# A change to a kernel

A Trainium2 kernel in raw Bass. Each change is traced through the code before it is run; then its result is given, and at the end why.

## The inputs

From the reference program:

~~~python
kernel_name = 'mk_conv_seq_d4_conv_nhwc512_r4_6b8c22'
~~~

The reference program's inputs, by name, type and shape:

~~~text
x: float32 [8, 16, 16, 128]
L0_conv_gn_gamma: float32 [128]
L0_conv_gn_beta: float32 [128]
L0_conv_wq: float32 [128, 128]
L0_conv_bq: float32 [128]
L0_conv_wk: float32 [128, 128]
L0_conv_bk: float32 [128]
L0_conv_wv: float32 [128, 128]
L0_conv_bv: float32 [128]
L1_conv_Wq: float32 [128, 16]
L1_conv_bq: float32 [16]
L1_conv_Wk: float32 [128, 16]
L1_conv_bk: float32 [16]
L1_conv_Wv: float32 [128, 128]
L1_conv_bv: float32 [128]
L1_conv_gamma: float32 [1]
L2_conv_Wb: float32 [128, 16]
L2_conv_Wc: float32 [128, 16]
L2_conv_Wd: float32 [128, 128]
L2_conv_gamma: float32 [1]
L3_conv_w_q: float32 [128, 128]
L3_conv_b_q: float32 [128]
L3_conv_w_k: float32 [128, 128]
L3_conv_b_k: float32 [128]
L3_conv_w_v: float32 [128, 128]
L3_conv_b_v: float32 [128]
L3_conv_w_o: float32 [128, 128]
L3_conv_b_o: float32 [128]
~~~

## The kernel

This version passes the check below. Parts that the changes do not touch are left out, as marked.

~~~python
import numpy as np
import concourse.bass as bass
from concourse import mybir
from contextlib import ExitStack
IMAGES, SIDE, C = 8, 16, 128
TOK = SIDE * SIDE
TILES = TOK // 128
GROUPS = 16
GN_EPS = 1e-3
DQK = C // 8
HEADS, DH = 8, 16
PSIDE = SIDE // 2
PTOK = PSIDE * PSIDE
HKEY = PTOK // HEADS
KEYS = HKEY * HEADS
STRIPS, STRIP = 4, 32
HALVES = HEADS // STRIPS
HTOK = TOK // HEADS
PAIRS = HEADS // 2
BANKS = 8
MASK_ROWS = STRIP // SIDE + 1
HALF = IMAGES // 2
BIG = float(2 ** 100)
def constants():
    n = np.full(PSIDE, 3.0)
    n[-1] = 2.0
    f = {"ident": np.eye(128), "group_avg": np.kron(np.eye(GROUPS), np.full((C // GROUPS,) * 2, 0.5 * GROUPS / C)),
         "inv_count": np.broadcast_to((1.0 / np.outer(n, n)).reshape(1, PTOK), (128, PTOK))}
    left, right = np.zeros((128, 128)), np.zeros((128, TILES * STRIP))
    rows = np.kron(np.eye(STRIP // SIDE), np.ones((1, SIDE)))
    left[:MASK_ROWS - 1], left[MASK_ROWS - 1] = np.tile(rows, STRIPS), 1.0
    right[:MASK_ROWS - 1], right[MASK_ROWS - 1] = np.tile(rows, TILES) * BIG, -BIG
    b = {"mask_left": left, "mask_right": right}
    return {k: v.astype(np.float32) for k, v in f.items()}, {k: v.astype(np.float32) for k, v in b.items()}
def arrange(i):
    def column(v):
        out = np.zeros((128, 1), np.float32)
        out[:v.shape[0], 0] = v
        return out
    def everywhere(v):
        return np.broadcast_to(v.reshape(1, -1), (128, v.size))
    def strips(w):
        out = np.zeros((w.shape[0], HEADS, STRIP), np.float32)
        out[:, :, 0:DH] = w.reshape(-1, HEADS, DH)
        return out.reshape(w.shape[0], HALVES * 128)
    def pair(k, v):
        both = np.stack([k.reshape(-1, HEADS, DH), v.reshape(-1, HEADS, DH)], axis=2)
        return np.repeat(both[:, :, None], STRIPS, axis=2)
    def halves(w):
        both = w.reshape(HALVES, 128 // HALVES, C).transpose(1, 0, 2).reshape(128 // HALVES, HALVES * C)
        return np.concatenate([both, both], axis=0)
    def strip(w):
        return np.concatenate([w, np.zeros((w.shape[0], STRIP - w.shape[1]), np.float32)], axis=1)
    bq3 = strips(i["L3_conv_b_q"].reshape(1, C)).reshape(HALVES, 128)
    bkv3 = pair(i["L3_conv_b_k"], i["L3_conv_b_v"]).reshape(HEADS, 128).T
    return [
        {"w0q": i["L0_conv_wq"], "w0k": i["L0_conv_wk"], "w0v": i["L0_conv_wv"],
         "gn_gamma": column(i["L0_conv_gn_gamma"]), "gn_beta": column(i["L0_conv_gn_beta"]),
         "bq0": column(i["L0_conv_bq"]), "bk0": column(i["L0_conv_bk"]), "bv0": column(i["L0_conv_bv"]),
         "bq1": column(i["L1_conv_bq"]), "bk1": column(i["L1_conv_bk"]), "bv1": column(i["L1_conv_bv"]),
         "gamma1": everywhere(i["L1_conv_gamma"]), "gamma2": everywhere(i["L2_conv_gamma"]), "bq3": bq3.T},
        {"w1q": strip(i["L1_conv_Wq"]), "w1k": strip(i["L1_conv_Wk"]), "w1v": i["L1_conv_Wv"],
         "w2q": strip(i["L2_conv_Wb"]), "w2k": strip(i["L2_conv_Wc"]), "w2v": i["L2_conv_Wd"]},
        {"w3q": strips(i["L3_conv_w_q"]), "w3o": halves(i["L3_conv_w_o"]), "bo3": everywhere(i["L3_conv_b_o"]), "bkv3": bkv3,
         "w3kv": pair(i["L3_conv_w_k"], i["L3_conv_w_v"]).reshape(128, HEADS * 128)},
    ]
def build(nc, x, packs, out):
    f32, bf16 = mybir.dt.float32, mybir.dt.bfloat16
    ALU, ACT, AX = mybir.AluOpType, mybir.ActivationFunctionType, mybir.AxisListType
# ... lines 70 to 72 left out
    with ctx:
        def sb(name, shape, dt=f32):
            return ctx.enter_context(nc.sbuf_tensor(name, shape, dt))
        def sem(name):
            return ctx.enter_context(nc.semaphore(name))
        CONST_F, CONST_B, W0, W12, W3 = range(5)
        packed = [sb(f"packed{n}", [128, ap.shape[1]], bf16 if n == CONST_B else f32) for n, (ap, _) in enumerate(packs)]
        part = {name: packed[n][:, a:b] for n, (_, where) in enumerate(packs) for name, (a, b) in where.items()}
        ident, group_avg, inv_count = part["ident"], part["group_avg"], part["inv_count"]
        mask_l, mask_r = part["mask_left"][0:MASK_ROWS, :], part["mask_right"][0:MASK_ROWS, :]
        x_all = sb("x_all", [128, IMAGES, TILES, C])
        x_in = [x_all[:, g] for g in range(IMAGES)]
        xT = [sb(f"xT{g}", [128, TOK]) for g in range(IMAGES)]
        qT = [sb(f"qT{g}", [128, 2, TOK]) for g in range(IMAGES)]
        v = [sb(f"v{g}", [128, TILES, C]) for g in range(IMAGES)]
        prob = [sb(f"prob{g}", [128, TILES, 512]) for g in range(IMAGES)]
        probT = [sb(f"probT{g}", [128, TILES, 512]) for g in range(IMAGES)]
        negmax = [sb(f"negmax{g}", [128, TILES, HEADS]) for g in range(IMAGES)]
        total = [sb(f"total{g}", [128, TILES]) for g in range(IMAGES)]
        inv = [sb(f"inv{g}", [128, TILES, HEADS]) for g in range(IMAGES)]
# ... lines 93 to 99 left out
        kv = [sb(f"kv{i}", [128, 2 * HEADS * KEYS]) for i in range(IMAGES // 2)]
        vdiag = [sb(f"vdiag{i}", [128, 2 * HEADS, 2, DH]) for i in range(IMAGES // 2)]
        windows = [probT[g][:, 1, 0:TOK].rearrange("p (t q) -> p t q", t=TILES) for g in range(IMAGES)]
        poolW = [prob[g][:, 0, 0:SIDE * PSIDE].rearrange("p (h w) -> p h w", w=PSIDE) for g in range(IMAGES)]
        q3 = [qT[g][:, :, :].rearrange("p a n -> p (a n)").rearrange("p (j a n) -> p j a n", j=HEADS, a=HALVES) for g in range(IMAGES)]
        prob3 = [prob[g][:, :, :].rearrange("p a n -> p (a n)").rearrange("p (i r m) -> p i r m", i=HEADS, r=TILES) for g in range(IMAGES)]
        oT, y = [sb(f"oT{g}", [128, HALVES, HEADS // TILES, HTOK]) for g in range(IMAGES)], x_in
        bank = [ctx.enter_context(nc.psum_tensor(f"bank{b}", [128, 512], f32)) for b in range(BANKS)]
        steps = [("norm", 0, 0), ("qk", 0, 4), ("v", 0, 3), ("scores", 0, 3), ("scale", 0, 2), ("probT", 0, 3), ("o", 0, 6)]
        steps += [("qk", 1, 1), ("v", 1, 1), ("scores", 1, 2), ("turn", 1, 2), ("o", 1, 2)]
        steps += [("qk", 2, 1), ("v", 2, 1), ("scores", 2, 3), ("scale", 2, 2), ("probT", 2, 2), ("o", 2, 2)]
        steps += [("pool", 3, 1), ("kv", 3, 3), ("q", 3, 3), ("vd", 3, 1), ("scores3", 3, 1), ("soft3", 3, 2), ("share3", 3, 2),
                  ("probT3", 3, 3), ("pv", 3, 1), ("y", 3, 2)]
        due, start = [], 0
        for n, (kind, layer, distance) in enumerate(steps):
            start += distance
            for g in range(IMAGES):
                if kind not in ("kv", "vd", "scores3", "y") and (kind, layer) not in (("qk", 1), ("qk", 2)):
                    due.append((start + g, -n, kind, layer, g))
                elif g % 2:
                    due.append((start + g, -n, kind, layer, g - 1))
        sequence = [task[2:] for task in sorted(due)]
        sequence.insert(sequence.index(("qk", 1, 0)), ("setup", 1, 0))
        sequence.insert(sequence.index(("qk", 0, 1)), ("group var", 0, HALF))
        order = [("xT", 0, 0), ("xT", 0, 2)]
        order += [("xT", 0, 4), ("group mean", 0, 0), ("xT", 0, 6), ("group var", 0, 0)]
        order += [("group mean", 0, HALF)]
        parts_of = {"kv": ("kv0", "kv1"), "scores3": tuple(f"scores{r}" for r in range(STRIPS)), "probT3": ("probT0", "probT1"),
                    "y": ("y0", "y1"), "norm": (), "scale": (), "turn": (), "pool": (), "setup": (), "soft3": (), "share3": ()}
        for step, layer, g in sequence:
            order += [(kind, layer, g) for kind in parts_of.get(step, (step,))]
        place = {tile: n for n, tile in enumerate(order)}
        filled = [sem(f"filled{b}") for b in range(BANKS)]
        drained = [sem(f"drained{b}") for b in range(BANKS)]
        def psum(kind, layer, g=0):
            return bank[place[kind, layer, g] % BANKS]
        def filled_by(kind, layer, g=0):
            return filled[place[kind, layer, g] % BANKS], 1
        def drained_by(kind, layer, g=0):
            return drained[place[kind, layer, g] % BANKS], 1
        def count(kind, layer, g=0):
            return place[kind, layer, g] // BANKS + 1
        def wait_filled(eng, kind, layer, g=0):
            eng.wait_ge(filled[place[kind, layer, g] % BANKS], count(kind, layer, g))
        def wait_drained(eng, kind, layer, g=0):
            eng.wait_ge(drained[place[kind, layer, g] % BANKS], count(kind, layer, g))
        def view(ap, n):
            return ap.rearrange("p (n f) -> p n f", n=n)
# ... lines 148 to 150 left out
        s_warm, s_half, s_zero = sem("warm_up_set"), sem("half_set"), sem("zeros_set")
        s_gated, s_bias = sem("gates_applied"), sem("biases_scaled")
        s_norm, s_moments, s_rstd, s_factors, s_normed = (sem(n) for n in (
            "norm_step", "channel_moments", "inverse_deviations", "norm_factors", "x_normed"))
        s_windows, s_turn = sem("windows_cleared"), sem("window_step")
        s_max, s_inv, s_scaled0, s_scaled1 = (sem(n) for n in ("max_ready", "inv_ready", "prob0_scaled", "prob1_scaled"))
        s_pool = sem("pool_step")
        s_max3, s_exp3, s_inv3, s_share3 = (sem(n) for n in (
            "max3_ready", "exp3_ready", "inv3_step", "prob3_scaled"))
        def nth(step, layer, g):
            return [(s, l, n) for s, l, n in sequence if s == step].index((step, layer, g)) + 1
        def keys_of(layer):
            return STRIP if layer == 1 else TOK
        def strip_bank(g, r):
            return f"scores{r}", 3, g - g % 2
        POOL_STEPS, TURN_STEPS = 5, 3
        block = ctx.enter_context(nc.Block())
        @block.sync
        def _(sp):
            for g in range(0, IMAGES, 4):
                sp.dma_start(x_all[:, g:g + 2], x_v[:, g:g + 2]).then_inc(s_x[g], 16)
            sp.dma_start(packed[W0][:, :], packs[W0][0]).then_inc(s_packed[W0], 16)
            for g in range(IMAGES):
                for t in range(TILES):
                    wait_drained(sp, f"y{t}", 3, g - g % 2)
                sp.dma_start(out_v[g], y[g][:, :, :]).then_inc(s_y, 16)
            sp.wait_ge(s_y, 16 * IMAGES)
        @block.gpsimd
        def _(pool):
            nc.gpsimd.memset(neg_half[:, :], -0.5).then_inc(s_half, 1)
            pool.wait_ge(s_half, 1)
            for n in range(2):
                wait_drained(pool, "group var", 0, n * HALF)
                at = slice(n * HALF, (n + 1) * HALF)
                nc.gpsimd.tensor_tensor(var_gn[:, at], var_gn[:, at], neg_half[:, :], ALU.pow).then_inc(s_rstd, 1)
            pool.wait_ge(s_packed[W12], 16)
            pool.wait_ge(s_packed[W0], 16)
            for w, gate in (("w1v", "gamma1"), ("w2v", "gamma2")):
                nc.gpsimd.tensor_scalar(part[w], part[w], part[gate], None, ALU.mult).then_inc(s_gated, 1)
            for g in range(IMAGES):
                nc.gpsimd.memset(windows[g], 0.0).then_inc(s_windows, 1)
            for step, layer, g in sequence:
                if step == "scale":
                    pool.wait_ge(s_inv, nth("scale", layer, g))
                    p = prob[g][:, 1, 0:keys_of(layer)]
                    nc.gpsimd.tensor_tensor(p, p, inv[g][:, 1, 0:1].broadcast_to([128, keys_of(layer)]), ALU.mult)\
                        .then_inc(s_scaled1, 1)
                if step == "setup":
                    for i in range(IMAGES // 2):
                        nc.gpsimd.memset(vdiag[i][:, :, :, :], 0.0).then_inc(s_zero, 1)
                if step == "share3":
                    pool.wait_ge(s_inv3, 2 * (g + 1))
                    for t in range(TILES):
                        p = view(prob[g][:, t, :], HEADS)
                        nc.gpsimd.tensor_tensor(p, p, inv[g][:, t, :].unsqueeze(2).broadcast_to([128, HEADS, KEYS]), ALU.mult)\
                            .then_inc(s_share3, 1)
                if step == "pool":
                    wait_drained(pool, "o", 2, g)
                    xi = xT[g][:, :].rearrange("p (h w) -> p h w", w=SIDE)
                    w, p = poolW[g], poolT[g // 2][:, g % 2, :, :]
                    first = g * POOL_STEPS
                    nc.gpsimd.tensor_tensor(w[:, :, :], xi[:, :, 0::2], xi[:, :, 1::2], ALU.add).then_inc(s_pool, 1)
                    pool.wait_ge(s_pool, first + 1)
                    nc.gpsimd.tensor_tensor(w[:, :, 0:PSIDE - 1], w[:, :, 0:PSIDE - 1], xi[:, :, 2::2], ALU.add)\
                        .then_inc(s_pool, 1)
                    pool.wait_ge(s_pool, first + 2)
                    nc.gpsimd.tensor_tensor(p, w[:, 0::2, :], w[:, 1::2, :], ALU.add).then_inc(s_pool, 1)
                    pool.wait_ge(s_pool, first + 3)
                    nc.gpsimd.tensor_tensor(p[:, 0:PSIDE - 1, :], p[:, 0:PSIDE - 1, :], w[:, 2::2, :], ALU.add).then_inc(s_pool, 1)
                    pool.wait_ge(s_pool, first + 4)
                    nc.gpsimd.tensor_tensor(p, p, view(inv_count, PSIDE), ALU.mult).then_inc(s_pool, 1)
        @block.scalar
        def _(act):
# ... lines 224 to 229 left out
            def normalise(g):
                act.wait_ge(s_factors, 2 * (g // HALF + 1))
                raw = view(psum("xT", 0, g - g % 2)[:, :], 2)[:, g % 2, :] if g < HALF else xT[g][:, :]
                nc.scalar.activation(xT[g][:, :], raw, ACT.Identity, bias=shift_gn[:, g:g + 1], scale=scale_gn[:, g:g + 1])\
                    .then_inc(*(drained_by("xT", 0, g - 1) if g < HALF and g % 2 else (s_normed, 1)))
            def values(layer, g):
                wait_filled(act, "v", layer, g)
                nc.scalar.activation(v[g][:, :, :], view(psum("v", layer, g)[:, 0:TOK], TILES), ACT.Copy)\
                    .then_inc(*drained_by("v", layer, g))
            def queries_keys(layer, g):
                wait_filled(act, "qk", layer, g)
                for n in range(2 * 2):
                    to, ps = qT[g + n // 2][0:DQK, n % 2, :], psum("qk", layer, g)[STRIP * n:STRIP * n + DQK, 0:TOK]
                    if layer == 1:
                        last = nc.scalar.activation(to, ps, ACT.Relu, bias=part[("bq1", "bk1")[n % 2]][0:DQK])
                    else:
                        last = nc.scalar.activation(to, ps, ACT.Copy)
                last.then_inc(*drained_by("qk", layer, g))
            def exponentials(layer, g):
                keys = keys_of(layer)
                act.wait_ge(s_max, nth("scores", layer, g))
                for t in range(TILES):
                    last = nc.scalar.activation(prob[g][:, t, 0:keys], psum("scores", layer, g)[:, keys * t:keys * t + keys],
                                                ACT.Exp, bias=negmax[g][:, t, 0:1], accum_out=total[g][:, t:t + 1])
                last.then_inc(*drained_by("scores", layer, g))
            def queries3(g):
                wait_filled(act, "q", 3, g)
# ... lines 257 to 260 left out
            def values3(g):
                wait_filled(act, "vd", 3, g)
                ps = psum("vd", 3, g)[:, 0:2 * PAIRS * STRIP].rearrange("p (i e) -> p i e", e=STRIP)
                vd = vdiag[g // 2][:, :, :, :].rearrange("p (i two) c e -> p i two c e", two=2)
                for c2 in range(2):
                    for odd in range(2):
                        last = nc.scalar.activation(vd[KEYS * c2:KEYS * c2 + KEYS, :, odd, c2, :],
                                                    ps[KEYS * odd:KEYS * odd + KEYS, :, DH:], ACT.Copy)
                last.then_inc(*drained_by("vd", 3, g))
            act.wait_ge(s_packed[CONST_F], 16)
            nc.scalar.activation(warm[:, :], ident[:, 0:1], ACT.Exp)
            for g in range(HALF, IMAGES, 2):
                wait_filled(act, "xT", 0, g)
                for n in range(2):
                    last = nc.scalar.activation(xT[g + n][:, :], view(psum("xT", 0, g)[:, :], 2)[:, n, :], ACT.Copy)
                last.then_inc(*drained_by("xT", 0, g))
            for step, layer, g in sequence:
                if step == "norm":
                    normalise(g)
                if step == "qk" and layer > 0:
                    queries_keys(layer, g)
                if step == "v":
                    values(layer, g)
                if step == "scores":
                    exponentials(layer, g)
                if step == "probT":
                    wait_filled(act, "probT", layer, g)
                    keys = TILES * keys_of(layer)
                    nc.scalar.activation(probT[g][:, 0, 0:keys], psum("probT", layer, g)[:, 0:keys], ACT.Copy)\
                        .then_inc(*drained_by("probT", layer, g))
                if step == "q":
                    if g == 0:
                        act.wait_ge(s_bias, 2)
                    queries3(g)
                if step == "vd":
                    if g == 0:
                        act.wait_ge(s_zero, IMAGES // 2)
                    values3(g)
                if step == "soft3":
                    for r2 in range(TILES):
                        wait_drained(act, *strip_bank(g, TILES * (g % 2) + r2))
                    nc.scalar.activation(prob[g][:, :, :], prob[g][:, :, :], ACT.Exp).then_inc(s_exp3, 1)
                if step == "probT3":
                    for t in range(TILES):
                        wait_filled(act, f"probT{t}", 3, g)
                        nc.scalar.activation(probT[g][:, t, :], psum(f"probT{t}", 3, g)[:, :], ACT.Copy)\
                            .then_inc(*drained_by(f"probT{t}", 3, g))
                if step == "pv":
                    wait_filled(act, "pv", 3, g)
                    nc.scalar.activation(oT[g][:, :, :, :].rearrange("p a j n -> p j a n"),
                                         psum("pv", 3, g)[:, 0:TOK].rearrange("p (j a n) -> p j a n", a=HALVES, n=HTOK), ACT.Copy)\
                        .then_inc(*drained_by("pv", 3, g))
        @block.vector
        def _(dve):
# ... lines 315 to 349 left out
                nc.vector.tensor_scalar(part["bv1"], part["bv1"], part["gamma1"], None, ALU.mult).then_inc(s_bias, 1)
# ... lines 351 to 357 left out
            def maxima(layer, g):
                wait_filled(dve, "scores", layer, g)
                nc.vector.tensor_reduce(out=negmax[g][:, :, 0], in_=view(psum("scores", layer, g)[:, 0:TILES * keys_of(layer)], TILES),
                                        op=ALU.max, axis=AX.X, negate=True).then_inc(s_max, 1)
            def scale_prob(layer, g):
                wait_drained(dve, "scores", layer, g)
                nc.vector.reciprocal(inv[g][:, :, 0], total[g][:, :]).then_inc(s_inv, 1)
                dve.wait_ge(s_inv, nth("scale", layer, g))
                p = prob[g][:, 0, 0:keys_of(layer)]
                nc.vector.tensor_scalar(p, p, inv[g][:, 0, 0:1], None, ALU.mult).then_inc(s_scaled0, 1)
            def turn_windows(g):
                wait_drained(dve, "scores", 1, g)
                nc.vector.reciprocal(inv[g][:, :, 0], total[g][:, :]).then_inc(s_turn, 1)
                dve.wait_ge(s_turn, TURN_STEPS * g + 1)
                p = prob[g][:, :, 0:STRIP]
                nc.vector.tensor_tensor(p, p, inv[g][:, :, 0:1].broadcast_to([128, TILES, STRIP]), ALU.mult).then_inc(s_turn, 1)
                dve.wait_ge(s_turn, TURN_STEPS * g + 2)
                dve.wait_ge(s_windows, g + 1)
                for s in range(STRIPS):
                    at = slice(STRIP * s, STRIP * s + STRIP)
                    last = nc.vector.transpose(windows[g][at, :, at], p[at])
                last.then_inc(s_turn, 1)
# ... lines 380 to 454 left out
        def _(pe):
            mm, transpose = nc.tensor.matmul, nc.tensor.transpose
            def begin(kind, layer, g=0):
                b, n = place[kind, layer, g] % BANKS, count(kind, layer, g)
                if n > 1:
                    pe.wait_ge(drained[b], n - 1)
                return bank[b]
            def averages(kind, g, of):
                mm(begin(kind, 0, g)[:, 0:2 * HALF], group_avg, of, start=True, stop=True).then_inc(*filled_by(kind, 0, g))
            def image_ready(layer, g):
                if layer == 0 and g < HALF and g % 2:
                    wait_drained(pe, "xT", 0, g - 1)
                elif layer == 0:
                    pe.wait_ge(s_normed, g // 2 + 1 if g < HALF else g - HALF // 2 + 1)
                else:
                    wait_drained(pe, "o", layer - 1, g)
            def project(layer, g):
                image_ready(layer, g)
                ps = begin("qk", layer, g)
                if layer == 0:
                    mm(ps[:, 0:TOK], part["w0q"], xT[g][:, :], start=True, stop=True)
                    last = mm(ps[:, TOK:], part["w0k"], xT[g][:, :], start=True, stop=True)
                else:
                    image_ready(layer, g + 1)
                    for n in range(2 * 2):
                        last = mm(ps[STRIP * n:STRIP * n + STRIP, 0:TOK], part[f"w{layer}" + "qk"[n % 2]], xT[g + n // 2][:, :],
                                  start=True, stop=True)
                last.then_inc(*filled_by("qk", layer, g))
            def values(layer, g):
                image_ready(layer, g)
                ps = begin("v", layer, g)
                for t in range(TILES):
                    last = mm(ps[:, C * t:C * t + C], xT[g][:, 128 * t:128 * t + 128], part[f"w{layer}v"], start=True, stop=True)
                last.then_inc(*filled_by("v", layer, g))
            def score(layer, g):
                wait_drained(pe, "qk", layer, g if layer == 0 else g - g % 2)
                q, k = (qT[g][0:C if layer == 0 else DQK, n, :] for n in range(2))
                ps = begin("scores", layer, g)
                if layer == 1:
                    mm(ps[:, 0:TILES * STRIP], mask_l, mask_r, start=True, stop=False, skip_group_check=True)
                for t in range(TILES):
                    at = slice(128 * t, 128 * t + 128)
                    if layer == 1:
                        for s in range(STRIPS):
                            rows = slice(128 * t + STRIP * s, 128 * t + STRIP * s + STRIP)
                            last = mm(ps[STRIP * s:STRIP * s + STRIP, STRIP * t:STRIP * t + STRIP], q[:, rows], k[:, rows],
                                      start=False, stop=t == TILES - 1, skip_group_check=True)
                    else:
                        last = mm(ps[:, TOK * t:TOK * t + TOK], q[:, at], k, start=True, stop=True)
                last.then_inc(*filled_by("scores", layer, g))
            def turn_prob(layer, g):
                ps = begin("probT", layer, g)
                for t, scaled in enumerate((s_scaled0, s_scaled1)):
                    pe.wait_ge(scaled, nth("scale", layer, g))
                    for k in range(keys_of(layer) // 128):
                        last = transpose(ps[:, TOK * k + 128 * t:TOK * k + 128 * t + 128], prob[g][:, t, 128 * k:128 * k + 128], ident)
                last.then_inc(*filled_by("probT", layer, g))
            def apply(layer, g):
                wait_drained(pe, "v", layer, g)
# ... lines 514 to 541 left out
            def turn_values3(g):
                wait_drained(pe, "kv1", 3, g)
                wait_drained(pe, "kv0", 3, g)
                ps = begin("vd", 3, g)
                for i in range(2 * PAIRS):
                    last = transpose(ps[:, STRIP * i:STRIP * i + STRIP], kv[g // 2][0:STRIP, 128 * i:128 * i + 128],
                                     ident[0:STRIP, 0:STRIP])
                last.then_inc(*filled_by("vd", 3, g))
# ... lines 550 to 568 left out
            def turn_prob3(g, rp):
                pair = g - g % 2
                pe.wait_ge(s_share3, TILES * (pair + rp) + g % 2 + 1)
                ps = begin(f"probT{rp}", 3, g)
                half = HEADS // TILES
                for jj in range(half):
                    last = transpose(ps[:, 128 * jj:128 * jj + 128],
                                     prob3[pair + rp][:, half * (g % 2) + jj, :, :].rearrange("p r m -> p (r m)"), ident)
                last.then_inc(*filled_by(f"probT{rp}", 3, g))
            def apply3(g):
                wait_drained(pe, "vd", 3, g - g % 2)
                wait_drained(pe, "probT0", 3, g)
                wait_drained(pe, "probT1", 3, g)
                ps = begin("pv", 3, g)
                half = HEADS // TILES
                for jj in range(half):
                    for t in range(TILES):
                        for rp in range(TILES):
                            strip, at = KEYS * t + STRIP * rp, 128 * jj + KEYS * t
                            last = mm(ps[strip:strip + STRIP, KEYS * jj:KEYS * jj + KEYS],
                                      vdiag[g // 2][:, HEADS * (g % 2) + half * t + jj, :, :].rearrange("p c e -> p (c e)"),
                                      probT[g][:, rp, at:at + KEYS], start=True, stop=True)
                last.then_inc(*filled_by("pv", 3, g))
            def out3(g):
                wait_drained(pe, "pv", 3, g)
                wait_drained(pe, "pv", 3, g + 1)
                banks = [begin(f"y{t}", 3, g) for t in range(TILES)]
                for i in range(2):
                    for t in range(TILES):
                        mm(banks[t][:, C * i:C * i + C], xT[g + i][:, 128 * t:128 * t + 128], ident, start=True, stop=False,
                           skip_group_check=True)
                    o = oT[g + i][:, :, :, :].rearrange("p a j n -> p a (j n)")
                    for a in range(HALVES):
                        for t in range(TILES):
                            at = slice(KEYS * t, KEYS * t + KEYS)
                            last = mm(banks[t][:, C * i:C * i + C], o[at, a, :], part["w3o"][at, C * a:C * a + C],
                                      start=False, stop=a == HALVES - 1, skip_group_check=True)
                            if i == 1 and a == HALVES - 1:
                                last.then_inc(*filled_by(f"y{t}", 3, g))
# ... lines 608 to 613 left out
            def group_means(g):
                pe.wait_ge(s_moments, g + HALF)
                averages("group mean", g, stats[:, g:g + HALF, :, 1])
            def group_variances(g):
                wait_drained(pe, "group mean", 0, g)
                averages("group var", g, spread[:, g:g + HALF, :])
# ... lines 620 to 622 left out
            FIRST = 13
            AFTER = (2, 2, 2, 8, 4)
# ... lines 625 to 639 left out
            pe.wait_ge(s_packed[W0], 16)
            for step, layer, g in sequence:
                if step == "qk":
                    if layer == 1 and g == 0:
                        pe.wait_ge(s_packed[W12], 16)
                        pe.wait_ge(s_gated, 2)
                    project(layer, g)
                if step == "group var":
                    group_variances(g)
                if step == "v":
                    values(layer, g)
                if step == "scores":
                    if layer == 1 and g == 0:
                        pe.wait_ge(s_packed[CONST_B], 16)
                    score(layer, g)
                if step == "probT":
                    turn_prob(layer, g)
                if step == "o":
# ... lines 658 to 665 left out
                    turn_values3(g)
                if step == "scores3":
                    scores3(g)
                if step == "probT3":
                    for rp in range(TILES):
                        turn_prob3(g, rp)
                if step == "pv":
                    apply3(g)
                if step == "y":
                    out3(g)
def kernel(**inputs):
# ... lines 677 to 686 left out
    for n, group in enumerate(groups):
        where, at = {}, 0
# ... lines 689 to 695 left out
        packs.append((nc.dram_tensor(f"in_pack{n}_dram", a.shape, _mybir.dt.from_np(a.dtype), kind="ExternalInput").ap(), where))
    x = nc.dram_tensor("in_x_dram", inputs["x"].shape, _mybir.dt.float32, kind="ExternalInput").ap()
    out = nc.dram_tensor("out_0_dram", (IMAGES, SIDE, SIDE, C), _mybir.dt.float32, kind="ExternalOutput").ap()
# ... lines 699 to 702 left out
~~~

## The check

Each version is built for the chip and then run in the instruction-level simulator with its race detector on. The run must end, and the outputs must be finite and agree with the reference within bounds. A version can fail by a data race, a semaphore race, a deadlock, NaN or inf, wrong values, a read of memory that it has not written, or a refusal by the build. The simulator fills memory that was never written with NaN and refuses most reads of bytes that still belong to an earlier tile. The race detector takes semaphore waits and drains, with what follows from them, as order. Queue order serves between TensorE's matmuls and transposes, except in the row-tile case below; on another engine it does not order a compute instruction's write after an earlier compute instruction's read, whatever the distance. It also counts as data races, when nothing orders them, two engines on one PSUM bank and 32-partition quadrant, reads included; two matmuls from different row tiles of one tiling mode into one bank and quadrant; and two Pool instructions in which different Q7 cores both read or both write the same 16 partitions, the cores being counted from each operand's start partition. A wait on an engine's compute instruction covers its earlier compute instructions. Most reads of SBUF or PSUM bytes last written under another tensor's name are refused, padding included.

## Change 1, to the kernel above

~~~diff
--- before.py
+++ after.py
@@ -20,6 +20,7 @@
 BANKS = 8
 MASK_ROWS = STRIP // SIDE + 1
 HALF = IMAGES // 2
+QUAD = STRIPS
 BIG = float(2 ** 100)
 def constants():
     n = np.full(PSIDE, 3.0)
@@ -28,8 +29,10 @@
          "inv_count": np.broadcast_to((1.0 / np.outer(n, n)).reshape(1, PTOK), (128, PTOK))}
     left, right = np.zeros((128, 128)), np.zeros((128, TILES * STRIP))
     rows = np.kron(np.eye(STRIP // SIDE), np.ones((1, SIDE)))
-    left[:MASK_ROWS - 1], left[MASK_ROWS - 1] = np.tile(rows, STRIPS), 1.0
-    right[:MASK_ROWS - 1], right[MASK_ROWS - 1] = np.tile(rows, TILES) * BIG, -BIG
+    for s in range(0, 128, STRIP):
+        one = s + MASK_ROWS - 1
+        left[s:one], left[one] = np.tile(rows, STRIPS), 1.0
+        right[s:one], right[one] = np.tile(rows, TILES) * BIG, -BIG
     b = {"mask_left": left, "mask_right": right}
     return {k: v.astype(np.float32) for k, v in f.items()}, {k: v.astype(np.float32) for k, v in b.items()}
 def arrange(i):
@@ -49,6 +52,8 @@
     def halves(w):
         both = w.reshape(HALVES, 128 // HALVES, C).transpose(1, 0, 2).reshape(128 // HALVES, HALVES * C)
         return np.concatenate([both, both], axis=0)
+    def in_strips(v):
+        return np.tile(np.concatenate([v, np.zeros(STRIP - v.shape[0], np.float32)]), STRIPS).reshape(128, 1)
     def strip(w):
         return np.concatenate([w, np.zeros((w.shape[0], STRIP - w.shape[1]), np.float32)], axis=1)
     bq3 = strips(i["L3_conv_b_q"].reshape(1, C)).reshape(HALVES, 128)
@@ -57,7 +62,7 @@
         {"w0q": i["L0_conv_wq"], "w0k": i["L0_conv_wk"], "w0v": i["L0_conv_wv"],
          "gn_gamma": column(i["L0_conv_gn_gamma"]), "gn_beta": column(i["L0_conv_gn_beta"]),
          "bq0": column(i["L0_conv_bq"]), "bk0": column(i["L0_conv_bk"]), "bv0": column(i["L0_conv_bv"]),
-         "bq1": column(i["L1_conv_bq"]), "bk1": column(i["L1_conv_bk"]), "bv1": column(i["L1_conv_bv"]),
+         "bq1": in_strips(i["L1_conv_bq"]), "bk1": in_strips(i["L1_conv_bk"]), "bv1": column(i["L1_conv_bv"]),
          "gamma1": everywhere(i["L1_conv_gamma"]), "gamma2": everywhere(i["L2_conv_gamma"]), "bq3": bq3.T},
         {"w1q": strip(i["L1_conv_Wq"]), "w1k": strip(i["L1_conv_Wk"]), "w1v": i["L1_conv_Wv"],
          "w2q": strip(i["L2_conv_Wb"]), "w2k": strip(i["L2_conv_Wc"]), "w2v": i["L2_conv_Wd"]},
@@ -79,11 +84,12 @@
         packed = [sb(f"packed{n}", [128, ap.shape[1]], bf16 if n == CONST_B else f32) for n, (ap, _) in enumerate(packs)]
         part = {name: packed[n][:, a:b] for n, (_, where) in enumerate(packs) for name, (a, b) in where.items()}
         ident, group_avg, inv_count = part["ident"], part["group_avg"], part["inv_count"]
-        mask_l, mask_r = part["mask_left"][0:MASK_ROWS, :], part["mask_right"][0:MASK_ROWS, :]
+        mask_l, mask_r = ([part[m][STRIP * i:STRIP * i + MASK_ROWS, :] for i in range(QUAD)] for m in ("mask_left", "mask_right"))
         x_all = sb("x_all", [128, IMAGES, TILES, C])
         x_in = [x_all[:, g] for g in range(IMAGES)]
         xT = [sb(f"xT{g}", [128, TOK]) for g in range(IMAGES)]
         qT = [sb(f"qT{g}", [128, 2, TOK]) for g in range(IMAGES)]
+        qk4 = [[sb(f"qk4_{layer}_{g}", [128, 2, TOK]) for g in range(0, IMAGES, QUAD)] for layer in (1, 2)]
         v = [sb(f"v{g}", [128, TILES, C]) for g in range(IMAGES)]
         prob = [sb(f"prob{g}", [128, TILES, 512]) for g in range(IMAGES)]
         probT = [sb(f"probT{g}", [128, TILES, 512]) for g in range(IMAGES)]
@@ -103,31 +109,45 @@
         poolW = [prob[g][:, 0, 0:SIDE * PSIDE].rearrange("p (h w) -> p h w", w=PSIDE) for g in range(IMAGES)]
         q3 = [qT[g][:, :, :].rearrange("p a n -> p (a n)").rearrange("p (j a n) -> p j a n", j=HEADS, a=HALVES) for g in range(IMAGES)]
         prob3 = [prob[g][:, :, :].rearrange("p a n -> p (a n)").rearrange("p (i r m) -> p i r m", i=HEADS, r=TILES) for g in range(IMAGES)]
-        oT, y = [sb(f"oT{g}", [128, HALVES, HEADS // TILES, HTOK]) for g in range(IMAGES)], x_in
+        oT, y = [sb(f"oT{i}", [128, HALVES, HEADS, HTOK]) for i in range(IMAGES // 2)], x_in
         bank = [ctx.enter_context(nc.psum_tensor(f"bank{b}", [128, 512], f32)) for b in range(BANKS)]
         steps = [("norm", 0, 0), ("qk", 0, 4), ("v", 0, 3), ("scores", 0, 3), ("scale", 0, 2), ("probT", 0, 3), ("o", 0, 6)]
-        steps += [("qk", 1, 1), ("v", 1, 1), ("scores", 1, 2), ("turn", 1, 2), ("o", 1, 2)]
-        steps += [("qk", 2, 1), ("v", 2, 1), ("scores", 2, 3), ("scale", 2, 2), ("probT", 2, 2), ("o", 2, 2)]
-        steps += [("pool", 3, 1), ("kv", 3, 3), ("q", 3, 3), ("vd", 3, 1), ("scores3", 3, 1), ("soft3", 3, 2), ("share3", 3, 2),
-                  ("probT3", 3, 3), ("pv", 3, 1), ("y", 3, 2)]
+        steps += [("qk4", 1, 1), ("v", 1, 1), ("scores", 1, 3), ("turn", 1, 2), ("o", 1, 2)]
+        steps += [("qk4", 2, 1), ("v", 2, 1), ("pair", 2, 3), ("scores", 2, 2), ("scale", 2, 2), ("probT", 2, 2), ("o", 2, 2)]
+        steps += [("pool", 3, 1)]
         due, start = [], 0
         for n, (kind, layer, distance) in enumerate(steps):
             start += distance
             for g in range(IMAGES):
-                if kind not in ("kv", "vd", "scores3", "y") and (kind, layer) not in (("qk", 1), ("qk", 2)):
+                if kind == "qk4":
+                    if g % QUAD == QUAD - 1:
+                        due.append((start + g, -n, kind, layer, g - QUAD + 1))
+                elif kind != "pair":
                     due.append((start + g, -n, kind, layer, g))
                 elif g % 2:
                     due.append((start + g, -n, kind, layer, g - 1))
+        even = [("pv", 7, 0), ("scores3", 3, 0), ("soft3", 3, 0), ("soft3", 3, 1), ("turn3", 5, 0), ("exp3", 3, 0), ("kv", 1, 0),
+                ("q", 1, 0), ("exp3", 3, 1)]
+        odd = [("y", 8, 0), ("share3", 4, 0), ("turn3", 6, 1), ("share3", 4, 1), ("vd", 2, 0), ("q", 2, 1)]
+        for n, (kind, distance, i) in enumerate(even + odd):
+            for g in range(0, IMAGES, 2):
+                due.append((start + g + 1 + distance, n - len(even + odd) - len(steps), kind, 3, g + i))
         sequence = [task[2:] for task in sorted(due)]
-        sequence.insert(sequence.index(("qk", 1, 0)), ("setup", 1, 0))
+        sequence.insert(sequence.index(("qk4", 1, 0)), ("setup", 1, 0))
         sequence.insert(sequence.index(("qk", 0, 1)), ("group var", 0, HALF))
         order = [("xT", 0, 0), ("xT", 0, 2)]
         order += [("xT", 0, 4), ("group mean", 0, 0), ("xT", 0, 6), ("group var", 0, 0)]
         order += [("group mean", 0, HALF)]
-        parts_of = {"kv": ("kv0", "kv1"), "scores3": tuple(f"scores{r}" for r in range(STRIPS)), "probT3": ("probT0", "probT1"),
-                    "y": ("y0", "y1"), "norm": (), "scale": (), "turn": (), "pool": (), "setup": (), "soft3": (), "share3": ()}
+        parts_of = {"qk4": ("q4", "k4"), "kv": ("kv0", "kv1"), "scores3": tuple(f"scores{r}" for r in range(STRIPS)), "y": ("y0", "y1")}
+        for kind in ("norm", "pair", "scale", "turn", "pool", "setup", "soft3", "exp3", "share3"):
+            parts_of[kind] = ()
         for step, layer, g in sequence:
-            order += [(kind, layer, g) for kind in parts_of.get(step, (step,))]
+            if step == "pair":
+                order += [("scores", layer, g), ("scores", layer, g + 1)]
+            elif step == "turn3":
+                order += [(f"probT{g % 2}", layer, g - g % 2 + i) for i in range(2)]
+            elif (step, layer) != ("scores", 2):
+                order += [(kind, layer, g) for kind in parts_of.get(step, (step,))]
         place = {tile: n for n, tile in enumerate(order)}
         filled = [sem(f"filled{b}") for b in range(BANKS)]
         drained = [sem(f"drained{b}") for b in range(BANKS)]
@@ -153,7 +173,7 @@
         s_norm, s_moments, s_rstd, s_factors, s_normed = (sem(n) for n in (
             "norm_step", "channel_moments", "inverse_deviations", "norm_factors", "x_normed"))
         s_windows, s_turn = sem("windows_cleared"), sem("window_step")
-        s_max, s_inv, s_scaled0, s_scaled1 = (sem(n) for n in ("max_ready", "inv_ready", "prob0_scaled", "prob1_scaled"))
+        s_max, s_inv, s_scaled = (sem(n) for n in ("max_ready", "inv_ready", "prob_scaled"))
         s_pool = sem("pool_step")
         s_max3, s_exp3, s_inv3, s_share3 = (sem(n) for n in (
             "max3_ready", "exp3_ready", "inv3_step", "prob3_scaled"))
@@ -178,6 +198,10 @@
         @block.gpsimd
         def _(pool):
             nc.gpsimd.memset(neg_half[:, :], -0.5).then_inc(s_half, 1)
+            for g in range(IMAGES):
+                nc.gpsimd.memset(windows[g], 0.0).then_inc(s_windows, 1)
+            for i in range(IMAGES // 2):
+                nc.gpsimd.memset(vdiag[i][:, :, :, :], 0.0).then_inc(s_zero, 1)
             pool.wait_ge(s_half, 1)
             for n in range(2):
                 wait_drained(pool, "group var", 0, n * HALF)
@@ -187,17 +211,7 @@
             pool.wait_ge(s_packed[W0], 16)
             for w, gate in (("w1v", "gamma1"), ("w2v", "gamma2")):
                 nc.gpsimd.tensor_scalar(part[w], part[w], part[gate], None, ALU.mult).then_inc(s_gated, 1)
-            for g in range(IMAGES):
-                nc.gpsimd.memset(windows[g], 0.0).then_inc(s_windows, 1)
             for step, layer, g in sequence:
-                if step == "scale":
-                    pool.wait_ge(s_inv, nth("scale", layer, g))
-                    p = prob[g][:, 1, 0:keys_of(layer)]
-                    nc.gpsimd.tensor_tensor(p, p, inv[g][:, 1, 0:1].broadcast_to([128, keys_of(layer)]), ALU.mult)\
-                        .then_inc(s_scaled1, 1)
-                if step == "setup":
-                    for i in range(IMAGES // 2):
-                        nc.gpsimd.memset(vdiag[i][:, :, :, :], 0.0).then_inc(s_zero, 1)
                 if step == "share3":
                     pool.wait_ge(s_inv3, 2 * (g + 1))
                     for t in range(TILES):
@@ -237,14 +251,14 @@
                 nc.scalar.activation(v[g][:, :, :], view(psum("v", layer, g)[:, 0:TOK], TILES), ACT.Copy)\
                     .then_inc(*drained_by("v", layer, g))
             def queries_keys(layer, g):
-                wait_filled(act, "qk", layer, g)
-                for n in range(2 * 2):
-                    to, ps = qT[g + n // 2][0:DQK, n % 2, :], psum("qk", layer, g)[STRIP * n:STRIP * n + DQK, 0:TOK]
+                for n, kind in enumerate(("q4", "k4")):
+                    wait_filled(act, kind, layer, g)
+                    to, ps = qk4[layer - 1][g // QUAD][:, n, :], psum(kind, layer, g)[:, 0:TOK]
                     if layer == 1:
-                        last = nc.scalar.activation(to, ps, ACT.Relu, bias=part[("bq1", "bk1")[n % 2]][0:DQK])
+                        done = nc.scalar.activation(to, ps, ACT.Relu, bias=part[("bq1", "bk1")[n]])
                     else:
-                        last = nc.scalar.activation(to, ps, ACT.Copy)
-                last.then_inc(*drained_by("qk", layer, g))
+                        done = nc.scalar.activation(to, ps, ACT.Copy)
+                    done.then_inc(*drained_by(kind, layer, g))
             def exponentials(layer, g):
                 keys = keys_of(layer)
                 act.wait_ge(s_max, nth("scores", layer, g))
@@ -277,7 +291,7 @@
             for step, layer, g in sequence:
                 if step == "norm":
                     normalise(g)
-                if step == "qk" and layer > 0:
+                if step == "qk4":
                     queries_keys(layer, g)
                 if step == "v":
                     values(layer, g)
@@ -296,19 +310,20 @@
                     if g == 0:
                         act.wait_ge(s_zero, IMAGES // 2)
                     values3(g)
-                if step == "soft3":
+                if step == "exp3":
                     for r2 in range(TILES):
                         wait_drained(act, *strip_bank(g, TILES * (g % 2) + r2))
                     nc.scalar.activation(prob[g][:, :, :], prob[g][:, :, :], ACT.Exp).then_inc(s_exp3, 1)
-                if step == "probT3":
-                    for t in range(TILES):
-                        wait_filled(act, f"probT{t}", 3, g)
-                        nc.scalar.activation(probT[g][:, t, :], psum(f"probT{t}", 3, g)[:, :], ACT.Copy)\
-                            .then_inc(*drained_by(f"probT{t}", 3, g))
+                if step == "turn3":
+                    rp = g % 2
+                    for i in (g - rp, g - rp + 1):
+                        wait_filled(act, f"probT{rp}", 3, i)
+                        nc.scalar.activation(probT[i][:, rp, :], psum(f"probT{rp}", 3, i)[:, :], ACT.Copy)\
+                            .then_inc(*drained_by(f"probT{rp}", 3, i))
                 if step == "pv":
                     wait_filled(act, "pv", 3, g)
-                    nc.scalar.activation(oT[g][:, :, :, :].rearrange("p a j n -> p j a n"),
-                                         psum("pv", 3, g)[:, 0:TOK].rearrange("p (j a n) -> p j a n", a=HALVES, n=HTOK), ACT.Copy)\
+                    nc.scalar.activation(oT[g // 2][:, :, :, :].rearrange("p a j n -> p j a n"),
+                                         psum("pv", 3, g)[:, :].rearrange("p (j a n) -> p j a n", a=HALVES, n=HTOK), ACT.Copy)\
                         .then_inc(*drained_by("pv", 3, g))
         @block.vector
         def _(dve):
@@ -363,8 +378,8 @@
                 wait_drained(dve, "scores", layer, g)
                 nc.vector.reciprocal(inv[g][:, :, 0], total[g][:, :]).then_inc(s_inv, 1)
                 dve.wait_ge(s_inv, nth("scale", layer, g))
-                p = prob[g][:, 0, 0:keys_of(layer)]
-                nc.vector.tensor_scalar(p, p, inv[g][:, 0, 0:1], None, ALU.mult).then_inc(s_scaled0, 1)
+                p = prob[g][:, :, 0:TOK]
+                nc.vector.tensor_tensor(p, p, inv[g][:, :, 0:1].broadcast_to([128, TILES, TOK]), ALU.mult).then_inc(s_scaled, 1)
             def turn_windows(g):
                 wait_drained(dve, "scores", 1, g)
                 nc.vector.reciprocal(inv[g][:, :, 0], total[g][:, :]).then_inc(s_turn, 1)
@@ -471,41 +486,57 @@
             def project(layer, g):
                 image_ready(layer, g)
                 ps = begin("qk", layer, g)
-                if layer == 0:
-                    mm(ps[:, 0:TOK], part["w0q"], xT[g][:, :], start=True, stop=True)
-                    last = mm(ps[:, TOK:], part["w0k"], xT[g][:, :], start=True, stop=True)
-                else:
-                    image_ready(layer, g + 1)
-                    for n in range(2 * 2):
-                        last = mm(ps[STRIP * n:STRIP * n + STRIP, 0:TOK], part[f"w{layer}" + "qk"[n % 2]], xT[g + n // 2][:, :],
+                mm(ps[:, 0:TOK], part["w0q"], xT[g][:, :], start=True, stop=True)
+                last = mm(ps[:, TOK:], part["w0k"], xT[g][:, :], start=True, stop=True)
+                last.then_inc(*filled_by("qk", layer, g))
+            def project4(layer, g):
+                for i in range(QUAD):
+                    image_ready(layer, g + i)
+                for kind in ("q4", "k4"):
+                    ps = begin(kind, layer, g)
+                    for i in range(QUAD):
+                        last = mm(ps[STRIP * i:STRIP * i + STRIP, 0:TOK], part[f"w{layer}{kind[0]}"], xT[g + i][:, :],
                                   start=True, stop=True)
-                last.then_inc(*filled_by("qk", layer, g))
+                    last.then_inc(*filled_by(kind, layer, g))
             def values(layer, g):
                 image_ready(layer, g)
                 ps = begin("v", layer, g)
                 for t in range(TILES):
                     last = mm(ps[:, C * t:C * t + C], xT[g][:, 128 * t:128 * t + 128], part[f"w{layer}v"], start=True, stop=True)
                 last.then_inc(*filled_by("v", layer, g))
-            def score(layer, g):
-                wait_drained(pe, "qk", layer, g if layer == 0 else g - g % 2)
-                q, k = (qT[g][0:C if layer == 0 else DQK, n, :] for n in range(2))
-                ps = begin("scores", layer, g)
-                if layer == 1:
-                    mm(ps[:, 0:TILES * STRIP], mask_l, mask_r, start=True, stop=False, skip_group_check=True)
+            def score0(g):
+                wait_drained(pe, "qk", 0, g)
+                q, k = (qT[g][:, n, :] for n in range(2))
+                ps = begin("scores", 0, g)
                 for t in range(TILES):
-                    at = slice(128 * t, 128 * t + 128)
-                    if layer == 1:
-                        for s in range(STRIPS):
-                            rows = slice(128 * t + STRIP * s, 128 * t + STRIP * s + STRIP)
-                            last = mm(ps[STRIP * s:STRIP * s + STRIP, STRIP * t:STRIP * t + STRIP], q[:, rows], k[:, rows],
-                                      start=False, stop=t == TILES - 1, skip_group_check=True)
-                    else:
-                        last = mm(ps[:, TOK * t:TOK * t + TOK], q[:, at], k, start=True, stop=True)
-                last.then_inc(*filled_by("scores", layer, g))
+                    last = mm(ps[:, TOK * t:TOK * t + TOK], q[:, 128 * t:128 * t + 128], k, start=True, stop=True)
+                last.then_inc(*filled_by("scores", 0, g))
+            def strip_of(layer, g):
+                wait_drained(pe, "q4", layer, g - g % QUAD)
+                wait_drained(pe, "k4", layer, g - g % QUAD)
+                at = STRIP * (g % QUAD)
+                return [qk4[layer - 1][g // QUAD][at:at + DQK, n, :] for n in range(2)]
+            def score1(g):
+                q, k = strip_of(1, g)
+                ps = begin("scores", 1, g)
+                mm(ps[:, 0:TILES * STRIP], mask_l[g % QUAD], mask_r[g % QUAD], start=True, stop=False, skip_group_check=True)
+                for t in range(TILES):
+                    for s in range(STRIPS):
+                        rows = slice(128 * t + STRIP * s, 128 * t + STRIP * s + STRIP)
+                        last = mm(ps[STRIP * s:STRIP * s + STRIP, STRIP * t:STRIP * t + STRIP], q[:, rows], k[:, rows],
+                                  start=False, stop=t == TILES - 1, skip_group_check=True)
+                last.then_inc(*filled_by("scores", 1, g))
+            def score2(g):
+                parts = [(*strip_of(2, g + i), begin("scores", 2, g + i)) for i in range(2)]
+                for t in range(TILES):
+                    for i, (q, k, ps) in enumerate(parts):
+                        last = mm(ps[:, TOK * t:TOK * t + TOK], q[:, 128 * t:128 * t + 128], k, start=True, stop=True)
+                        if t == TILES - 1:
+                            last.then_inc(*filled_by("scores", 2, g + i))
             def turn_prob(layer, g):
                 ps = begin("probT", layer, g)
-                for t, scaled in enumerate((s_scaled0, s_scaled1)):
-                    pe.wait_ge(scaled, nth("scale", layer, g))
+                pe.wait_ge(s_scaled, nth("scale", layer, g))
+                for t in range(TILES):
                     for k in range(keys_of(layer) // 128):
                         last = transpose(ps[:, TOK * k + 128 * t:TOK * k + 128 * t + 128], prob[g][:, t, 128 * k:128 * k + 128], ident)
                 last.then_inc(*filled_by("probT", layer, g))
@@ -576,28 +607,30 @@
                                      prob3[pair + rp][:, half * (g % 2) + jj, :, :].rearrange("p r m -> p (r m)"), ident)
                 last.then_inc(*filled_by(f"probT{rp}", 3, g))
             def apply3(g):
-                wait_drained(pe, "vd", 3, g - g % 2)
-                wait_drained(pe, "probT0", 3, g)
-                wait_drained(pe, "probT1", 3, g)
+                wait_drained(pe, "vd", 3, g)
+                for rp in range(TILES):
+                    for i in range(2):
+                        wait_drained(pe, f"probT{rp}", 3, g + i)
                 ps = begin("pv", 3, g)
                 half = HEADS // TILES
-                for jj in range(half):
-                    for t in range(TILES):
-                        for rp in range(TILES):
-                            strip, at = KEYS * t + STRIP * rp, 128 * jj + KEYS * t
-                            last = mm(ps[strip:strip + STRIP, KEYS * jj:KEYS * jj + KEYS],
-                                      vdiag[g // 2][:, HEADS * (g % 2) + half * t + jj, :, :].rearrange("p c e -> p (c e)"),
-                                      probT[g][:, rp, at:at + KEYS], start=True, stop=True)
+                for i in range(2):
+                    for jj in range(half):
+                        for t in range(TILES):
+                            for rp in range(TILES):
+                                strip, at, to = KEYS * t + STRIP * rp, 128 * jj + KEYS * t, KEYS * (half * i + jj)
+                                last = mm(ps[strip:strip + STRIP, to:to + KEYS],
+                                          vdiag[g // 2][:, HEADS * i + half * t + jj, :, :].rearrange("p c e -> p (c e)"),
+                                          probT[g + i][:, rp, at:at + KEYS], start=True, stop=True)
                 last.then_inc(*filled_by("pv", 3, g))
             def out3(g):
                 wait_drained(pe, "pv", 3, g)
-                wait_drained(pe, "pv", 3, g + 1)
                 banks = [begin(f"y{t}", 3, g) for t in range(TILES)]
                 for i in range(2):
                     for t in range(TILES):
                         mm(banks[t][:, C * i:C * i + C], xT[g + i][:, 128 * t:128 * t + 128], ident, start=True, stop=False,
                            skip_group_check=True)
-                    o = oT[g + i][:, :, :, :].rearrange("p a j n -> p a (j n)")
+                    half = HEADS // TILES
+                    o = oT[g // 2][:, :, half * i:half * i + half, :].rearrange("p a j n -> p a (j n)")
                     for a in range(HALVES):
                         for t in range(TILES):
                             at = slice(KEYS * t, KEYS * t + KEYS)
@@ -640,18 +673,24 @@
             pe.wait_ge(s_packed[W0], 16)
             for step, layer, g in sequence:
                 if step == "qk":
+                    project(layer, g)
+                if step == "qk4":
+                    project4(layer, g)
+                if step == "group var":
+                    group_variances(g)
+                if step == "v":
                     if layer == 1 and g == 0:
                         pe.wait_ge(s_packed[W12], 16)
                         pe.wait_ge(s_gated, 2)
-                    project(layer, g)
-                if step == "group var":
-                    group_variances(g)
-                if step == "v":
                     values(layer, g)
-                if step == "scores":
-                    if layer == 1 and g == 0:
+                if step == "scores" and layer == 0:
+                    score0(g)
+                if step == "scores" and layer == 1:
+                    if g == 0:
                         pe.wait_ge(s_packed[CONST_B], 16)
-                    score(layer, g)
+                    score1(g)
+                if step == "pair":
+                    score2(g)
                 if step == "probT":
                     turn_prob(layer, g)
                 if step == "o":
@@ -666,9 +705,9 @@
                     turn_values3(g)
                 if step == "scores3":
                     scores3(g)
-                if step == "probT3":
-                    for rp in range(TILES):
-                        turn_prob3(g, rp)
+                if step == "turn3":
+                    for i in range(2):
+                        turn_prob3(g - g % 2 + i, g % 2)
                 if step == "pv":
                     apply3(g)
                 if step == "y":
~~~

### Trace

1. Hunks in order.
   - QUAD=4. The mask constants repeat their 3 rows at partitions 0, 32, 64, 96; `in_strips` repeats bq1 and bk1 at each strip.
   - `mask_l`, `mask_r` become lists of four slices. New `qk4` holds 4 tensors [128,2,256]; `oT` becomes 4 tensors of double width.
   - The schedule gets `qk4`, `pair`, `turn3`, `exp3` and the even/odd lists; `order` and `parts_of` follow. `s_scaled` replaces two semaphores.
   - Pool: windows and vdiag memsets move to the front; its half of `scale` goes.
   - ACT: `queries_keys` drains q4 and k4; `exp3`, `turn3` and paired `pv` replace the old steps.
   - DVE: `scale_prob` does both tiles.
   - PE: `project4`, `score0/1/2`, paired `apply3` and `out3`; the W12 and gate waits move to `v`.

2. Start times by adding distances: norm 0, qk0 4, v0 7, scores0 10, scale0 12, probT0 15, o0 21, qk4(1) 22, v1 23, scores1 26, turn 28, o1 30, qk4(2) 31, v2 32, pair 35, scores2 37, scale2 39, probT2 41, o2 43, pool 44. A qk4 task for g=0 is due at start+3, so (1,0) is at 25 and (1,4) at 29; layer 2 has 34 and 38.

3. Does `project4` read w1q before its DMA? The wait `pe.wait_ge(s_packed[W12], 16)` now stands under `v`, layer 1, g=0, due at 23, while qk4(1,0) is due at 25. The PE meets the wait first, so the weights have landed. `s_gated >= 2` also stands there, ahead of the first w1v read.

4. Are images ready? qk4(1,0) waits for o(0,0..3) drained; o(0,3) is at 24. qk4(1,4) at 29 needs o(0,7) at 28. Layer 2: 34 needs o(1,3) at 33, and 38 needs o(1,7) at 37. scores1(0) at 26 follows 25; scores1(4) at 30 follows 29. pair(0) is at 36 after 34, pair(4) at 40 after 38. Every wait points backwards.

5. q4 and k4 contents. Four matmuls write 32-partition strips at 0, 32, 64, 96, all of K=128, with weights padded to 32 columns. All 128 rows of columns 0:256 are written, so the full ACT read finds written data. Bias is [128,1], 16 values plus 16 zeros, four times: 128 values. It sits in W0, which the PE waits for before any such fill. `qk4` has separate tensors per layer and quad, so no write follows an earlier reader.

6. Row tiles. `strip_of` gives partitions 32(g%4) to +16, and `mask_l[g % QUAD]` starts at the same partition with 3 rows. Within one bank of `score1`, the mask and the strip matmuls are therefore on one row tile. In `score2`, images g and g+1 use row tiles 32 apart. Do they share a bank? `order` adds the two scores tiles consecutively, so their places differ by one and the banks differ. The Trainium skill's PSUM page makes different row tiles in one bank the hazard; the previous tile in each bank is separated by `begin`'s drained wait. Starts 0/32/64/96 are legal row positions for these operands of 16 and 3 rows.

7. Mask values: for s=96, `one`=98, rows 96:98 hold the two-row tile and row 98 holds 1 or -BIG. The sum stays BIG-BIG=0 or -BIG. The gaps between are zeros from the packed DMA and are not read.

8. Can `pair` deadlock on banks, being filled earlier than its drain step? Pair(2) at 38 runs after scores2(1). After its two tiles come v2(6), q4, k4 at 38; at 39 scale2(0), then scores2(2) drains the first, then v2(7); at 40 scores2(3) drains the second. At most five tiles follow the first tile before its drain step, below eight. Pair(0) at 36: v2(4), o1(6), then scores2(0) at 37. Pair(6) at 42: o2(0), probT2(2), then scores2(6). No PE step waits on a drain that lies later in the sequence. Closed by the counts.

9. Semaphore counts: scores steps run 10-17, 26-33, 37-44, so `nth("scores", ...)` rises in DVE order. `scale` runs 12-19 and 39-46; DVE alone increments `s_scaled` once per step, and the PE waits that count before both tiles' transposes.

10. `scale_prob`: DVE waits scores drained, which covers both exponentials, then its own `s_inv` before reading inv. The shape is [128,2,256] with broadcast inv, all SBUF. Does layer 1's reciprocal overwrite inv while layer 0's read is pending? `s_scaled` leads through PE transposes, o0, qk4, scores1 and ACT's drain back to DVE, so it is ordered. Pool's removed wait on `s_inv` had no other use.

11. Pool memsets early: windows are probT[:,1,0:256], untouched before `turn`; layer 0 and 2 use probT[:,0]. vdiag is first written by ACT after `s_zero >= 4`. `pool` still waits o2 drained, which follows PE's transposes and DVE's scaling of prob[g], so poolW may overwrite it.

12. Layer 3 dates for pair 0: kv and q(0) 46, vd and q(1) 47, scores3, both soft3 and both exp3 48, share3 49, turn3(0) 50, turn3(1) 51, pv 52, y 53. pool(1) at 45 precedes kv. For the last pair add 6: kv 52 after pool(7) at 51, y 59. At one time the negative keys put the lists' order first: pv of two pairs before, scores3, soft3, soft3, turn3 of the previous pair, exp3, kv, q, exp3. The four strip banks are asked for and drained with no allocation between.

13. `turn_prob3`: rp=0 needs `s_share3` 1 and 2 for pair 0, rp=1 needs 3 and 4; share3(0), share3(1) at 49 give 4. `order` lists probT{rp} for g and g+1 as the PE fills them. ACT waits the strip drains before `exp3`. The DVE bodies of soft3 and sums3 are left out.

14. `apply3`: `to` = 64(4i+jj), largest 448+64=512, exactly one bank; K=128 throughout. ACT reads 512 = 8·2·32 into oT [2,8,32]. `out3` takes j from 4i to 4i+4, whose (j n) merges contiguously to 128 columns. `apply3` waits all four probT drains and vd; one pv drain covers both images.

15. Space: qk4 adds 8 KiB and oT stays at 8 KiB. Printed tensors come near 157 KiB with it, against about 208 KiB; the omitted allocations are seven lines.

16. Buffer reuse: qT now serves layer 0 and then q3. ACT writes q3 after a PE fill issued after score0's reads, so it is ordered. v[g] at layers 1 and 2 is rewritten after o of the previous layer was drained.

17. Weighing: no fault follows from the printed lines. The riskiest new access is the early-filled layer 2 score pair on two row tiles; consecutive places and `begin` close it. The left-out DVE dispatch keeps some doubt. The forecast is that the version passes.

Verdict before the run: it passes the check (chance of passing: 86 in 100).

### Result

The version passed the check.

## Why change 1 passed

A near version failed with a data race:

~~~text
RaceCondition: Single-core race (core 0)
READ(packed3) without proper synchronization with prior op WRITE(packed3) that updates packed_loaded3 to 16, but this READ only waited on packed_loaded3 >= 0. The prior op is SDMA packets on HWDGE queue of Activation (qActDynamicHW) engines 0,1,2,3,4,5,6,7,8,9,10,11,12,13,14,15 (#3 on engine 0).
Prior Instruction I-213 : ACT DMACopy out=[dt.float32@packed3_set:[[384, 128], [1, 384]]] in=[dt.float32@in_pack3_dram_set:[[384, 128], [1, 384]]] queue=qActDynamicHW mode=Copy oob_is_err=True cce_op=AluOpType.bypass single_packet=False ant_dge_precooked=True  update:S[packed_loaded3]+=16
[cut]
~~~

From that version to this one:

~~~diff
--- before.py
+++ after.py
@@ -676,11 +676,11 @@
                     project(layer, g)
                 if step == "qk4":
-                    if layer == 1 and g == 0:
-                        pe.wait_ge(s_packed[W12], 16)
-                        pe.wait_ge(s_gated, 2)
                     project4(layer, g)
                 if step == "group var":
                     group_variances(g)
                 if step == "v":
+                    if layer == 1 and g == 0:
+                        pe.wait_ge(s_packed[W12], 16)
+                        pe.wait_ge(s_gated, 2)
                     values(layer, g)
                 if step == "scores" and layer == 0:
~~~

The place at issue is the first PE read of `packed[W12]` (`packed3`). `v` layer 1 starts at 23, while `("qk4", 1, 0)` is due at 22+3=25, so `values(1, 0)` reads `part["w1v"]` before `project4(1, 0)` reads `w1q`. The passing version puts `pe.wait_ge(s_packed[W12], 16)` and `pe.wait_ge(s_gated, 2)` in front of that `v`.

The near version kept both under `qk4`. Its message reports a read of `packed3` that waited only for `packed_loaded3 >= 0` against I-213, the loading DMA. The reader is not named; likely it is that `w1v` matmul. The same read would also race Pool's gating write (not run as a report).

In the kernel before the change, `v` also came first: both are due at 23, and `-n` sorts `v` ahead of `qk`. What covered it was Pool's `scale` half: Pool waits for W12 and gates, later increments `s_scaled1`, and `turn_prob` for layer 0 waits for that. Change 1 deletes this chain, so the PE needs a wait that covers the load and the gating at or ahead of that `v`.

The rule is the check's: semaphore waits, with what follows from them, are order. The DMA page of the Trainium skill agrees that only the full 16 means the data has landed.

On a chip. No chip run of this version is shown, and a pass in the simulator leaves that open.

The trace in hindsight. The forecast was right. Step 3 decided it: 23 comes before 25, so the wait under `v` covers both `w1v` and `w1q`.

Step 10 follows only the removed `s_inv` wait; it omits that the removed `s_scaled1` increment had ordered the PE after the W12 load and the gating. Step 17 ranks the score pair as riskiest, whereas the near version broke at step 3's place.

Steps 12, 13 and 16 lean partly on left-out bodies (`scores3`, `soft3`, `sums3`, `queries3`). The pass settles, for the simulator, the doubt about the left-out DVE dispatch and the total space.

To carry over. When a step is moved to another engine, list what its removed increments ordered transitively, and recompute from the sort keys which step first reads each DMA-loaded weight, so that the load wait stands before that read.
